# A change to a kernel

A Trainium2 kernel in Tile. Each change is traced through the code before it is run; then its result is given, and at the end why.

## The inputs

From the reference program:

~~~python
kernel_name = 'mk_gnn_resnorm_d1_gnn_r8_a28e6c'
def setup_inputs(seed: int=0):
    np.random.seed(seed)
    _w = jnp.asarray
    def _rec_inputs():
        import jax
        import jax.numpy as jnp
        _gk = jax.random.key(seed)
        x = -0.0005121 + 1.001 * jax.random.normal(jax.random.fold_in(_gk, 1), (6250, 64), jnp.float32)
        src = jax.random.randint(jax.random.fold_in(_gk, 2), (200000,), 0, 6250, jnp.int32)
        dst = jax.random.randint(jax.random.fold_in(_gk, 3), (200000,), 0, 6250, jnp.int32)
        _o = jnp.argsort(dst, stable=True)
        src = src[_o]
        dst = dst[_o]
        edge_attr_32 = 0.000196303 + 1.00016 * jax.random.normal(jax.random.fold_in(_gk, 11), (200000, 32), jnp.float32)
        edge_attr_9 = 1.05584e-05 + 1.00008 * jax.random.normal(jax.random.fold_in(_gk, 12), (200000, 9), jnp.float32)
        node_vec = 0.00452826 + 1.00397 * jax.random.normal(jax.random.fold_in(_gk, 14), (6250,), jnp.float32)
        return (x, src, dst, edge_attr_32, edge_attr_9, node_vec)
    x, src, dst, edge_attr_32, edge_attr_9, node_vec = _rec_inputs()
    def _L0_gnn_setup():
        import jax, jax.numpy as jnp
        import numpy as np
        N = 6250
        E = 100000
        F = 64
        M = 9
        D = 32
        H = 64
        AVG_DEG = E / N
        key = jax.random.key(seed)
        ks = jax.random.split(key, 14)
        features = jax.random.normal(ks[0], (N, F), jnp.float32)
        edge_index = jax.random.randint(ks[1], (2, E), 0, N)
        edge_attr = jax.random.normal(ks[2], (E, D), jnp.float32)
        edge_sh = jax.random.normal(ks[3], (E, M), jnp.float32)
        c_noise = jax.random.normal(ks[4], (N,), jnp.float32)
        W1 = jax.random.normal(ks[5], (D, H), jnp.float32) / np.sqrt(D)
        b1 = jnp.zeros((H,), jnp.float32)
        W2 = jax.random.normal(ks[6], (H, M), jnp.float32) / np.sqrt(H)
        b2 = jnp.zeros((M,), jnp.float32)
        W_tp = jax.random.normal(ks[7], (F, M, F), jnp.float32) / np.sqrt(F * M)
        Wn1 = jax.random.normal(ks[8], (1, H), jnp.float32)
        bn1 = jnp.zeros((H,), jnp.float32)
        Wn2 = jax.random.normal(ks[9], (H, 2 * F), jnp.float32) / np.sqrt(H)
        bn2 = jnp.zeros((2 * F,), jnp.float32)
        return dict(features=features, edge_index=edge_index, edge_attr=edge_attr, edge_sh=edge_sh, c_noise=c_noise, W1=W1, b1=b1, W2=W2, b2=b2, W_tp=W_tp, Wn1=Wn1, bn1=bn1, Wn2=Wn2, bn2=bn2)
    _L0_gnn_all = _L0_gnn_setup()
    _L0_gnn_in = {k: v for k, v in _L0_gnn_all.items() if k in ('W1', 'b1', 'W2', 'b2', 'W_tp', 'Wn1', 'bn1', 'Wn2', 'bn2')}
    del _L0_gnn_all
    return {'x': x, 'src': src, 'dst': dst, 'edge_attr_32': edge_attr_32, 'edge_attr_9': edge_attr_9, 'node_vec': node_vec, 'L0_gnn_W1': _L0_gnn_in['W1'], 'L0_gnn_b1': _L0_gnn_in['b1'], 'L0_gnn_W2': _L0_gnn_in['W2'], 'L0_gnn_b2': _L0_gnn_in['b2'], 'L0_gnn_W_tp': _L0_gnn_in['W_tp'], 'L0_gnn_Wn1': _L0_gnn_in['Wn1'], 'L0_gnn_bn1': _L0_gnn_in['bn1'], 'L0_gnn_Wn2': _L0_gnn_in['Wn2'], 'L0_gnn_bn2': _L0_gnn_in['bn2']}
~~~

## The kernel

This version passes the check below. Parts that the changes do not touch are left out, as marked.

~~~python
from contextlib import ExitStack
import concourse.bass as bass
import concourse.tile as tile
from concourse import mybir
from concourse._compat import with_exitstack
F32 = mybir.dt.float32
I32 = mybir.dt.int32
U8 = mybir.dt.uint8
F16 = mybir.dt.float16
F32R = mybir.dt.float32r
AF = mybir.ActivationFunctionType
ALU = mybir.AluOpType
AX = mybir.AxisListType
P = 128
N, F, M, D, H, E = 6250, 64, 9, 32, 64, 200000
NJ = 49
NPAD = P * NJ
NT = (E + P - 1) // P
KB = 16
NBLK = (NT + KB - 1) // KB
W = 7
KW = KB * W
ZT = 8
FB = 2
AHEAD = 5
LEAD = 2
LB = 2
Q = 5
J = 7
SPS = 4
SPG = range(7, NBLK, SPS)
SPR = P // SPS
EPS = 1e-5
KH = 8
NROW = NPAD + P
NACC = 4
def rows(ap, n):
    return bass.AP(tensor=ap.tensor, offset=ap.offset, ap=[[0, n]] + [list(s) for s in ap.ap])
def pair(q):
    return [g for g in (2 * q - 1, 2 * q) if 0 <= g < NBLK]
def picked(g):
    return Q - 2 if g in (0, NBLK - 1) else Q - (g % 40 != 30)
def tiles(g):
    return min(KB, NT - g * KB)
def even(pool, p, n, dt, **kw):
    per = 32
    return pool.tile([p, -(-n // per) * per], dt, **kw)[:, 0:n]
@with_exitstack
def gnn_resnorm_kernel(ctx: ExitStack, tc: tile.TileContext, x, src, dst, dst_row, ea, sh, cn,
                       w1, b1, w2, b2, wtp, wn1, bn1, wn2, bn2, out):
    nc = tc.nc
    consts = ctx.enter_context(tc.tile_pool(name="consts", bufs=1))
    dram = ctx.enter_context(tc.tile_pool(name="dram", bufs=1, space=bass.MemoryType.DRAM))
    src_i = consts.tile([P, NBLK * KB], I32)
    dst_i = consts.tile([P, NBLK * KB], I32)
    w1bd = consts.tile([P, 2 * H], F32)
# ... lines 57 to 59 left out
    wtc2 = consts.tile([P, 5, F], F32)
    flag_i = even(consts, 1, 1, I32, name="flag_i")
    gam = consts.tile([P, NJ, F], F32)
    xb = consts.tile([P, NJ, F], F32)
    eps = even(consts, P, 1, F32, name="eps")
    with ExitStack() as fast:
        loads = fast.enter_context(tc.tile_pool(name="loads", bufs=3))
        work = fast.enter_context(tc.tile_pool(name="work", bufs=2))
        gath = fast.enter_context(tc.tile_pool(name="gath", bufs=AHEAD + 1))
        keep = fast.enter_context(tc.tile_pool(name="keep", bufs=1))
        psum = fast.enter_context(tc.tile_pool(name="psum", bufs=1, space=bass.MemoryType.PSUM))
        late = fast.enter_context(tc.tile_pool(name="late", bufs=2))
        pzw = [psum.tile([P, 4 * P], F32, tag=f"pz{i}", name=f"pzw{i}") for i in range(2)]
        pxw = [psum.tile([P, 4 * P], F32, tag=f"px{i}", name=f"pxw{i}") for i in range(3)]
        px_at, px_read, px_n = [0], [0], [2]
        def px_next():
            px_at[0] = (px_at[0] + 1) % px_n[0]
            return pxw[px_at[0]]
        def nk_p():
            return pxw[px_read[0]][:, 4 * P - 8:4 * P - 8 + J]
        def wi_p():
            return pxw[px_read[0]][:, 4 * P - 16:4 * P - 16 + W]
        hs, hs_dma = {}, {}
        due, read_by = {}, {}
        def room(g):
            hs[g] = gath.tile([P, KB, F], F32, tag="hs", name=f"hs{g}")
            hs_dma[g] = []
            due[g] = list(range(g * KB + (g in SPG), g * KB + tiles(g) - picked(g)))
        def gather(g, left=1, after=None):
            if g >= NBLK:
                return
            for k in range(-(-len(due[g]) // left)):
                t = due[g].pop(0)
                d = nc.gpsimd.indirect_dma_start(
                    out=hs[g][:, t - g * KB, :], out_offset=None, in_=x,
                    in_offset=bass.IndirectOffsetOnAxis(ap=src_i[:, t:t + 1], axis=0))
                if k == 0 and after is not None:
                    tc.add_manual_dep(d.ins, after.ins.name, mybir.DependencyInfo(
                        mybir.DependencyClass.Sync, mybir.DependencyReason.DATA), reason="its turn")
                hs_dma[g].append(d)
        row_a = keep.tile([len(SPG), P], I32)
        x8 = x.bitcast(U8).rearrange("n c -> (n c)")
        def load_rows(g, e0):
            _, vs = nc.values_load_multi_w_load_instructions(
                row_a[SPG.index(g):SPG.index(g) + 1, e0:e0 + SPR], engines=[mybir.EngineType.SP],
                min_val=0, max_val=4 * F * (NPAD - 1),
                skip_runtime_bounds_check_because="src is below N, as for the gathers")
            for k in range(SPR):
                nc.sync.dma_start(hs[g][e0 + k:e0 + k + 1, 0, :].bitcast(U8), x8[bass.ds(vs[k], 4 * F)].unsqueeze(0))
        pace = {}
        def beats(g, units):
            if g < NBLK:
                pace.update(g=g, done=0.0, every=units / max(1, len(due[g])))
                pace["next"] = pace["every"] / 2
        def beat(units, mm):
            if not pace:
                return
            pace["done"] += units
            while due[pace["g"]] and pace["done"] >= pace["next"]:
                gather(pace["g"], len(due[pace["g"]]), mm)
                pace["next"] += pace["every"]
        def beats_end():
            g = pace.pop("g", None)
            if g is not None and due[g]:
                gather(g)
            pace.clear()
        ident = keep.tile([P, P], F32)
        ident2 = keep.tile([P, F], F32)
        w2p = keep.tile([P, D], F32)
        b2c = even(keep, P, 1, F32, name="b2c")
        xs_w = keep.tile([P, 2 * NJ * F + 64], F32R)
# ... lines 131 to 133 left out
        nf = keep.tile([P, 2 * P], F32)
# ... lines 135 to 137 left out
        ztw = keep.tile([P, 4 * 5 * KB * 8], F32)
# ... lines 139 to 145 left out
        C = NBLK * Q
        jl = even(keep, P, C, F32, name="jl")
        kd = dram.tile([C, P], F16, name="kd")
        cn_d = dram.tile([P, NJ], F32, name="cn_d")
# ... lines 150 to 152 left out
        wn2a = keep.tile([H + 1, 2 * F], F32)
        ht = [keep.tile([H + 1, 4, P], F32, name=f"ht{k}") for k in range(2)]
# ... lines 155 to 159 left out
            def take():
                nc.vector.tensor_copy(s_f[:, 0:(g2 - g0) * Q].rearrange("p (g k) -> p g k", k=Q),
                                      src_i.rearrange("p (g k) -> p g k", k=KB)[:, g0:g2, KB - Q:])
                if g1 == NBLK:
                    nc.vector.tensor_copy(s_f[:, (g2 - g0) * Q:], src_i[:, NT - Q:NT])
# ... lines 165 to 176 left out
        def keys_turn(g0, kf, kt, p_kt=None):
            c0 = g0 * Q
            if p_kt is None:
                p_kt = psum.tile([P, 2, 4 * P], F32, tag="p1", name=f"p_kt{g0}")[:, 0, 0:P]
            nc.tensor.transpose(p_kt[0:KC * Q], kf, ident)
            nc.scalar.copy(kt[0:KC * Q], p_kt[0:KC * Q])
            return lambda: nc.sync.dma_start(kd[c0:c0 + KC * Q, :], kt[0:KC * Q])
        def relative(k0, k1):
            nc.vector.tensor_sub(rel[:, k0:k1], dst_i[:, k0:k1], row_r[:, k0:k1])
            if k1 == NBLK * KB:
                nc.vector.memset(rel[:, NT:], 0.0)
                if E % P:
                    nc.vector.memset(rel[E % P:, NT - 1:NT], 0.0)
        row_r = gam.rearrange("p j f -> p (j f)")[:, NBLK * KB:2 * NBLK * KB].bitcast(I32)
        KC = (NBLK - LB) // -(-(NBLK - LB) * Q // P)
        KN = 10 * KB
        def setup(temp):
# ... lines 194 to 212 left out
            first_i = temp.tile([NBLK, KB], I32)
            cn_j = temp.tile([NJ, P], F32)
            def loads_behind(x_read):
                d = nc.sync.dma_start(src_i[:, AHEAD * KB:], src[:, AHEAD * KB:])
                tc.add_manual_dep(d.ins, x_read.ins.name, mybir.DependencyInfo(
# ... lines 218 to 231 left out
            lo_i = temp.tile([P, NBLK], I32)
            nc.gpsimd.iota(lo_i, pattern=[[P, NBLK // 2], [P, 2]], base=-P, channel_multiplier=0)
            n_i = temp.tile([P, 2 * P], I32)
            nc.gpsimd.iota(n_i, pattern=[[1, 2 * P]], base=0, channel_multiplier=0)
            sel_i = temp.tile([P, P], I32)
            nc.gpsimd.iota(sel_i, pattern=[[1, P]], base=0, channel_multiplier=-W)
            p_i = temp.tile([P, 1], I32)
            nc.gpsimd.iota(p_i, pattern=[[1, 1]], base=0, channel_multiplier=1)
            nk_i = temp.tile([P, J], I32)
# ... lines 241 to 245 left out
            pf = temp.tile([P, 1], F32)
# ... lines 247 to 251 left out
            ones = temp.tile([P, P], F32)
            nc.vector.memset(ones, 1.0)
            sel_a = temp.tile([P, P], F32)
            nc.vector.tensor_scalar(sel_a[0:KB], sel_i[0:KB], -0.5, None, op0=ALU.is_gt)
            sel = temp.tile([P, P], F32)
            nc.vector.scalar_tensor_tensor(sel[0:KB], sel_i[0:KB], W - 0.5, sel_a[0:KB],
                                           op0=ALU.is_lt, op1=ALU.mult)
            one = temp.tile([1, 1], F32)
            nc.vector.memset(one, 0.0)
            def keys_first(g, kf, pk, act=False):
                pk_t[g] = pk
                spread = []
                for t in range(picked(g)):
# ... lines 265 to 267 left out
                    if act:
                        nc.scalar.mul(dg, ident, kf[:, c:c + 1])
                    else:
                        nc.vector.tensor_scalar(dg, ident, kf[:, c:c + 1], None, op0=ALU.mult)
                    spread.append(lambda t=t, dg=dg: nc.tensor.matmul(pk_t[g][:, t, :], ones, dg,
# ... lines 273 to 275 left out
            def high(h):
                return nc.scalar.copy(xs[0][:, h], xh[h])
            def low(h):
                nc.vector.tensor_sub(xs[1][:, h], xh[h], xs[0][:, h].bitcast(F32))
# ... lines 280 to 282 left out
            pk_0 = psum.tile([P, 2, 2 * P], F32, tag="s", name="pk_0").rearrange("p s e -> p (s e)")
# ... lines 284 to 300 left out
            def numbers(k):
                nc.scalar.copy(pxw[k][:, 4 * P - 8:4 * P - 8 + J], nk)
                nc.scalar.copy(pxw[k][:, 4 * P - 16:4 * P - 16 + W], wi)
            pick(0, 0, [spread[0:2], [lambda: hidden(0)], spread[2:4]])
            gather(1, 3, read_by[0, 0])
            first_t = temp.tile([NBLK, KB], F32)
            nc.scalar.copy(first_t, first_i)
            pw_i = temp.tile([P, 1], I32)
            nc.vector.tensor_scalar(pw_i, pf, 147.0, None, op0=ALU.mult)
            nc.vector.tensor_scalar(pw_i, pw_i, 10, None, op0=ALU.logical_shift_right)
            pw = temp.tile([P, 1], F32)
# ... lines 312 to 314 left out
            row_f = temp.tile([P, len(SPG)], F32)
            nc.vector.tensor_scalar(row_f, src_i[:, SPG[0] * KB:NBLK * KB:SPS * KB], 4.0 * F, None, op0=ALU.mult)
            pick(0, 1)
            gather(1, 2, read_by[0, 1])
            p_row = pzw[0][0:len(SPG), 0:P]
# ... lines 320 to 326 left out
            cn_s = temp.tile([P, NJ], F32)
            nc.scalar.copy(cn_s, p_cn)
            nc.sync.dma_start(cn_d, cn_s)
            second(0)
            numbers(0)
            hots(1, 0, 1)
            kb = [ztw[:, k * P:k * P + KC * Q] for k in range(6)]
            for f in keys_of(LB, LB + KC, kb):
                f()
            pick(0, 2)
            gather(1, 1, read_by[0, 2])
            numbers(1)
# ... lines 339 to 342 left out
            kt = temp.tile([P, P], F16)
            def keys_out():
                keys_turn(LB, kb[0], kt, pzw[1][:, 0:P])()
            pick(1, 0, [[lambda: None] * 3 + [keys_out]])
            gather(2, 4, read_by[1, 0])
            load_keys(LB)
# ... lines 349 to 355 left out
            nc.sync.dma_start(b2r, rows(b2, P))
            for f in weights(0):
                f()
            nc.vector.memset(wtc2[F:P, 4], 0.0)
            zero = temp.tile([P, 1], F32)
# ... lines 361 to 363 left out
            hots(1, 2, 3)
            pick(1, 1)
            gather(2, 3, read_by[1, 1])
            second(1)
            windows(0)
            hots(1, 3, Q)
            numbers(2)
            pick(1, 2)
            gather(2, 2, read_by[1, 2])
            px_n[0] = 3
# ... lines 374 to 376 left out
            hots(2, 0, 1)
            for f in weights(1):
                f()
            hots(2, 1, 2)
            pick(1, 3)
            gather(2, 1, read_by[1, 3])
            relative(2 * KB, KN)
# ... lines 384 to 389 left out
        def reach(k):
            if k < 2:
                nc.vector.tensor_reduce(ext[:, k:k + 1], rel, AX.X, (ALU.max, ALU.min)[k])
                return
            at = late.tile([KB, NBLK], F32, tag="at", name="at", bufs=1)
            nc.vector.tensor_sub(at, first_f, lo[0:KB])
            nc.vector.memset(bad, 0.0)
            for i, op in enumerate((ALU.max, ALU.min)):
                nc.vector.tensor_reduce(ext[0:KB, 2 + i:3 + i], at, AX.X, op)
            for i, (n, lim, op) in enumerate(((P, W - 0.5, ALU.is_gt), (P, -0.5, ALU.is_lt),
                                              (KB, 2 * P - W + 0.5, ALU.is_gt), (KB, -0.5, ALU.is_lt))):
                nc.vector.tensor_scalar(bad[0:n, i:i + 1], ext[0:n, i:i + 1], lim, None, op0=op)
        def reach_all(p_bad):
            nc.tensor.matmul(p_bad, nf[:, 1:2], bad, start=True, stop=True)
            n_bad = late.tile([1, 1], F32, tag="nb", name="n_bad", bufs=1)
            def count():
                nc.vector.tensor_reduce(n_bad, p_bad, AX.X, ALU.add)
                nc.vector.tensor_copy(flag_i, n_bad)
            return count
        cb = {}
        def gate_load(j0):
            nj = min(4, NJ - j0)
            cb[j0] = loads.tile([H, 4, P], F32, tag="cb", name=f"cb{j0}", bufs=2)
            nc.sync.dma_start(cb[j0][:, :nj].rearrange("h j p -> h (j p)"), rows(cn_v[j0 * P:(j0 + nj) * P], H))
        def gate_hidden(j0):
            nj = min(4, NJ - j0)
            nc.scalar.activation(ht[j0 // 4 % 2][0:H, :nj], cb.pop(j0)[:, :nj], AF.Silu, bias=bn1c, scale=wn1c)
        def gate(j, pe):
            nc.vector.tensor_scalar(gam[:, j, :], pe[:, 0:F], 1.0, 0.25, op0=ALU.add, op1=ALU.mult)
            nc.vector.tensor_add(xb[:, j, :], xb[:, j, :], pe[:, F:2 * F])
# ... lines 420 to 422 left out
        def finish(j0, j1, sums):
            y = late.tile([P, j1 - j0, F], F32, tag="y", name=f"y{j0}")
            middle, end = finish_nodes(nc, late, eps, sums, y, gam[:, j0:j1, :], xb[:, j0:j1, :], j0)
            def store():
                o = end()
                stores.append(lambda: nc.sync.dma_start(out_v[:, j0:j1, :], o))
            ends.extend([middle, store])
        def finish_block(j, sums):
            y = late.tile([P, 1, F], F32, tag="y", name=f"y{j}")[:, 0]
            st = late.tile([P, 6], F32, tag="sq", name=f"st{j}")
            mv = late.tile([P, 2], F32, tag="mean", name=f"mv{j}")
            var = late.tile([P, 1], F32, tag="var", name=f"var{j}")
            def first():
                nc.vector.tensor_mul(y, sums, gam[:, j])
                nc.vector.tensor_add(y, y, xb[:, j])
            def spread():
                nc.vector.bn_stats(st, y)
                nc.vector.bn_aggr(mv, st)
                nc.scalar.activation(var, mv[:, 1:2], AF.Sqrt, bias=eps)
            def end():
                nc.vector.reciprocal(var, var)
                o = late.tile([P, 1, F], F32, tag="o", name=f"o{j}")
                nc.vector.tensor_scalar(o[:, 0], y, mv[:, 0:1], var, op0=ALU.subtract, op1=ALU.mult)
                nc.sync.dma_start(out_v[:, j:j + 1, :], o)
            return first, spread, end
        ea_t, sh_t, oh_t, kr_t, st, a, zs = {}, {}, {}, {}, {}, {}, {}
        def load(g):
            n = min(LB, NBLK - g)
            e = loads.tile([P, LB, KB * P // 4], F32, tag="ea", name=f"ea{g}")
            s = loads.tile([P, LB, KB, M], F32, tag="sh", name=f"sh{g}")
# ... lines 453 to 455 left out
            def part(a0, a1):
                nc.sync.dma_start(e[:, a0:a1, :], ea[g + a0:g + a1].rearrange("g p c -> p g c"))
            def rest():
                nc.sync.dma_start(s[:, :n].rearrange("p g k m -> p g (k m)"), sh[g:g + n].rearrange("g p c -> p g c"))
# ... lines 460 to 464 left out
        def near(g):
            n = min(LB, NBLK - g)
            o = loads.tile([P, LB * KB, W], F32, tag="oh", name=f"oh{g}")
            nc.vector.tensor_tensor(
                o[:, :n * KB, :], rel[:, g * KB:(g + n) * KB].unsqueeze(2).to_broadcast([P, n * KB, W]),
                (wi_p() if g > 2 else wi)[:, None, :].to_broadcast([P, n * KB, W]), op=ALU.is_equal)
            for i in range(n):
                oh_t[g + i] = o[:, i * KB:(i + 1) * KB, :]
        def load_keys(g):
            n = min(LB, NBLK - g)
            kr = loads.tile([P, LB, Q, P], F16, tag="kr", name=f"kr{g}", bufs=2)
            nc.sync.dma_start(kr[:, 0:n].rearrange("p g t e -> p (g t e)"),
                              rows(kd[g * Q:(g + n) * Q, :].rearrange("c e -> (c e)"), P))
            for i in range(n):
                kr_t[g + i] = kr[:, i, Q - picked(g + i):, :]
        p1_t = {}
        def hidden(g, act=True, beside=None):
            e = ea_t.pop(g)
            p1 = psum.tile([P, 2, 4 * P], F32, tag="p1", name=f"p1_{g}")
            p1_t[g] = p1
            if beside:
                beside(p1[:, :, 2 * P:])
            half = [p1[:, 0, 0:2 * P], p1[:, 1, 0:2 * P], pzw[0][:, 2 * P:], pzw[1][:, 2 * P:]]
            for s in range(2):
                for q in range(4):
                    mm = nc.tensor.matmul(half[q][s * H:(s + 1) * H].rearrange("p (c t e) -> p c t e", c=4, t=2),
                                     w1bd[q * D:(q + 1) * D, (q % 2) * H:(q % 2 + 1) * H],
                                     e[q * D:(q + 1) * D].rearrange("p (s t c e) -> p s c t e", s=2, t=2, c=4)[:, s],
                                     start=True, stop=True)
            beat(4.5, mm)
            st[g] = work.tile([P, 4, 2 * P], F32, tag="st", name=f"st{g}")
            if act:
                hidden_act(g)
        def hidden_act(g, parts=(0, 1, 2)):
            if 0 in parts:
                nc.scalar.activation(st[g][:, 0:2], p1_t.pop(g)[:, :, 0:2 * P], AF.Silu, bias=b1c)
            for q in range(2):
                if q + 1 not in parts:
                    continue
                nc.scalar.activation(st[g][:, 2 + q], pzw[q][:, 2 * P:], AF.Silu, bias=b1c)
        p2, p2s = {}, {}
        def second(g):
            s = st.pop(g)
            p2[g] = psum.tile([P, 2, 2 * P], F32, tag="s", name=f"p2_{g}")
            for c in range(KB // 4):
                mm = nc.tensor.matmul(p2[g][c * D:(c + 1) * D, 0, :].rearrange("p (q e) -> p q e", q=4), w2p,
                                 s[:, :, c * 2 * D:(c + 1) * 2 * D], start=True, stop=True)
            beat(3.4, mm)
            p2s[g] = work.tile([P, 2 * P], F32, tag="p2s", name=f"p2s{g}")
            nc.scalar.activation(p2s[g], p2[g][:, 0, :], AF.Identity, bias=b2c)
        def weights(g):
            p, v = p2.pop(g), p2s.pop(g)
            def part():
                nc.vector.transpose(p[:, 1, :], v)
                sw = p[:, 0, 0:KB * M].rearrange("p (t m) -> p t m", m=M)
                sh = sh_t.pop(g)
                for i in range(2):
                    nc.vector.tensor_mul(
                        sw.rearrange("p (q s t) m -> p q s t m", s=2, t=2)[:, :, i],
                        p[:, 1, :].rearrange("p (q t d) -> p q t d", q=4, t=2)[:, :, :, i * M:(i + 1) * M],
                        sh.rearrange("p (q s t) m -> p q s t m", s=2, t=2)[:, :, i])
                a[g] = work.tile([P, KB, M, W], F32, tag="a", name=f"a{g}")
                nc.vector.tensor_mul(a[g], oh_t.pop(g)[:, :, None, :].to_broadcast([P, KB, M, W]),
                                     sw.unsqueeze(3).to_broadcast([P, KB, M, W]))
            return [part]
        hot_k = {}
        pk_t = {}
        def hots(g, t0, t1):
            n_p = nk if g in pk_t else nk_p()
            for t in range(t0, min(t1, picked(g))):
                hot_k[g, t] = late.tile([P, J, P], F32R, tag="hot_k", name=f"hot_k{g}_{t}", bufs=7)
                keys = pk_t[g] if g in pk_t else kr_t[g]
                nc.vector.tensor_tensor(hot_k[g, t], keys[:, t, None, :].to_broadcast([P, J, P]),
                                        n_p.unsqueeze(2).to_broadcast([P, J, P]), op=ALU.is_equal)
        def pick(g, t, other=()):
            other = [f for fs in other for f in fs]
            q = picked(g) if g < NBLK else 0
            if t >= q:
                for f in other:
                    f()
                return
            px = px_next()[:, 0:F * J].rearrange("p (f l) -> p f l", l=J)
            for h in range(J):
                for i in range(2):
                    mm = nc.tensor.matmul(px.rearrange("p f l -> p (f l)"), hot_k[g, t][:, h, :],
                                     xs[i][:, h].rearrange("p f l -> p (f l)"),
                                     start=(h == 0 and i == 0), stop=(h == J - 1 and i == 1))
                    if i == 1 and other:
                        other.pop(0)()
                    beat(1, mm)
            for f in other:
                f()
            xm = late.tile([P, F, J], F32, tag="xm", name=f"xm{g}_{t}")
            c = (g + 1) * Q - q + t
            nc.vector.scalar_tensor_tensor(xm, li[:, None, :].to_broadcast([P, F, J]), jl[:, c:c + 1], px,
                                           op0=ALU.is_equal, op1=ALU.mult)
            px_read[0] = px_at[0]
            read_by[g, t] = nc.vector.tensor_reduce(hs[g][:, tiles(g) - q + t, :], xm, AX.X, ALU.add)
        def sums(g):
            z = zs[g] = zt[:, g % 4]
            if tiles(g) < KB:
                nc.vector.memset(z[:, :, tiles(g):, :], 0.0)
            return z
        def windows(g, k0s=None, last=None):
            nk = tiles(g)
            end = g == NBLK - 1
            hsg, ag = hs[g], a[g]
            z = zs[g] if g in zs else sums(g)
            for k0 in range(0, nk, ZT) if k0s is None else k0s:
                n = min(ZT, nk - k0)
                k1 = 0
                if last is not None:
                    n, k1 = (n, n - 1) if last else (n - 1, 0)
                pz = [pzw[k0 // ZT][:, 0:ZT // 2 * M * W].rearrange("p (k m w) -> p k m w", m=M, w=W)] * 2
                if end and last is not False:
                    pe = px_next()[:, 0:ZT // 2 * M * W].rearrange("p (k m w) -> p k m w", m=M, w=W)
                    pz = [pe if last else pz[0], pe]
                for k in range(k1, n):
                    v = k % 2
                    mm = nc.tensor.matmul(pz[v][v * F:(v + 1) * F, k // 2].rearrange("p m w -> p (m w)"),
                                          hsg[:, k0 + k, :], ag[:, k0 + k].rearrange("p m w -> p (m w)"),
                                          start=True, stop=True)
                    if k % 4 == 3:
                        beat(3.3, mm)
                    if k0 + k == 0:
                        for d in hs_dma.pop(g)[(g not in SPG):]:
                            tc.add_manual_dep(mm.ins, d.ins.name, mybir.DependencyInfo(
                                mybir.DependencyClass.Sync, mybir.DependencyReason.DATA), reason="rows of the group")
                for v in range(2):
                    for h in range(2):
                        k = k1 + (v - k1) % 2
                        if k >= n:
                            continue
                        copy = nc.vector.tensor_copy if last is False else nc.scalar.copy
                        copy(
                            z[h * F:(h + 1) * F, 0:5 - h, k0 + k:k0 + n:2, :].rearrange("p m k w -> p k m w"),
                            pz[v][v * F:(v + 1) * F, k // 2:(n + 1 - v) // 2, h:M:2, :])
        r, hot, carry, yt = {}, {}, {}, {}
        def halves(q, pr):
            n = len(pair(q))
            r[q] = work.tile([KW, 2, 2, F], F32R, tag="r", name=f"r{q}")
            nc.scalar.copy(r[q][:, 0:n, 0], pr)
            nc.vector.tensor_sub(r[q][:, 0:n, 1], pr, r[q][:, 0:n, 0].bitcast(F32))
            marks(q)
        def marks(q):
            for g in pair(q):
                if g in hot:
                    continue
                hot[g] = work.tile([KW, 2 * P], F32R, tag="c", name=f"c{g}")
                nc.vector.tensor_scalar(hot[g], nf[0:KW], nid[0:KW, g:g + 1], None, op0=ALU.is_equal)
        def project(q, pt=None):
            gs = pair(q)
            z = [zs.pop(g).rearrange("p c k w -> p c (k w)") for g in gs]
            if len(gs) == 1:
                pr = pt[0:KW, 0:F]
                for c in range(5):
                    nc.tensor.matmul(pr, z[0][:, c], wtc2[:, c, :], start=(c == 0), stop=(c == 4))
                return lambda: halves(q, pr.unsqueeze(1)), None
            if pt is None:
                pt = psum.tile([P, 2, 4 * P], F32, tag="p1", name=f"pt{q}")[:, 0, 0:KW]
            for c in range(5):
                for h in range(2):
                    mm = nc.tensor.matmul(pt[h * F:(h + 1) * F], wtc2[:, c, :], z[h][:, c], start=(c == 0), stop=(c == 4))
            beat(12, mm)
            rt = work.tile([P, KW], F32, tag="rt", name=f"rt{q}")
            def turn(rp):
                nc.tensor.transpose(rp, rt, ident)
                return lambda: halves(q, rp.rearrange("p (g f) -> p g f", g=2))
            return lambda: nc.scalar.copy(rt, pt), turn
        def place(q, pd):
            gs = pair(q)
            def part(k):
                nc.tensor.matmul(pd, r[q][:, k].rearrange("p s f -> p (s f)"), hot.pop(gs[k]),
                                 start=(k == 0), stop=(k == len(gs) - 1))
                if k == len(gs) - 1:
                    r.pop(q)
                    if q < NJ:
                        carry[q] = work.tile([P, P], F32, tag="carry", name=f"carry{q}")
                        nc.scalar.copy(carry[q], pd[:, P:2 * P])
                    if q > 0:
                        yt[q - 1] = work.tile([P, P], F32, tag="yt", name=f"yt{q}", bufs=3)
                        nc.vector.tensor_add(yt[q - 1], pd[:, 0:P], carry.pop(q - 1))
            return [lambda k=k: part(k) for k in range(len(gs))]
        def bring(j0, j1, py):
            return [lambda j=j: nc.tensor.matmul(py[:, j - j0], yt.pop(j), ident2, start=True, stop=True)
                    for j in range(j0, j1)]
        ps_t = {}
        turns = {}
        def nodes(i):
            if i == NBLK - 2:
                return place(i // 2 - 1, ps_t.pop(i)[:, 0])
            if i % 2 == 0 or i < 3:
                return []
            return place((i - 3) // 2, psum.tile([P, 2, 2 * P], F32, tag="s", name=f"ps{i}")[:, 0])
        def middle(i):
            j = i - 2
            q = (i - 6) // 2
            soon, reads, late_pu = [], [], []
            def beside(pu):
                if 0 <= j < NJ:
                    nc.tensor.matmul(pu[:, 0, 0:P], ht[j // 4 % 2][:, j % 4], wn2a, start=True, stop=True)
                    soon.append(lambda: gate(j, pu[:, 0, 0:P]))
                if i == 60:
                    reads.append(reach_all(pu[0:1, 1, P:P + 4]))
                if i % 2 == 1:
                    late_pu.append(pu[:, 0, P:P + KW])
                elif i - 1 in turns:
                    turn = turns.pop(i - 1)
                    if turn:
                        reads.append(turn(pu[0:KW, 0, P:2 * P]))
                if i % 2 == 0 and q >= 0 and q % FB == FB - 1:
                    py = pu[:, 1, 0:P].rearrange("p (j f) -> p j f", f=F)
                    for f in bring(q + 1 - FB, q + 1, py):
                        f()
                    reads.append(lambda: finish(q + 1 - FB, q + 1, py))
            hidden(i + 2, act=False, beside=beside)
            second(i + 1)
            hidden_act(i + 2)
            for f in soon:
                f()
            def projected():
                for pu in late_pu:
                    read, turns[i] = project(i // 2, pu)
                    read()
            return reads, projected
        def late_turn(i, q):
            ps_t[i] = psum.tile([P, 2, 2 * P], F32, tag="s", name=f"ps{i}")
            read = turns.pop(i - 1)(ps_t[i][0:KW, 1, 0:P])
            py = ps_t[i][:, 1, P:].rearrange("p (j f) -> p j f", f=F)
            for f in bring(q - 1, q + 1, py):
                f()
            read()
            finish(q - 1, q + 1, py)
        with tc.manual_schedule(), tc.tile_pool(name="temp", bufs=1) as temp:
            kb, kt = setup(temp)
            more_of = {2: keys_of(LB + KC, LB + 2 * KC, kb), 4: keys_of(LB + 2 * KC, LB + 3 * KC, kb),
                       8: keys_of(LB + 3 * KC, NBLK, kb),
                       6: [lambda k=k: relative(KN + k, min(KN + k + 352, NBLK * KB))
                           for k in range(0, NBLK * KB - KN, 352)]}
            tables = []
            for i in range(1, NBLK):
                if i + AHEAD < NBLK:
                    room(i + AHEAD)
                if i % LB == 0 and i + LB < NBLK:
                    near(i + LB)
                if i % LB == 1 and i + 1 + LB < NBLK:
                    load(i + 1 + LB)
                    load_keys(i + 1 + LB)
                if i % 4 == 3 and i + 1 < NJ:
                    gate_load(i + 1)
                for g in SPG:
                    if AHEAD - SPS < g - i <= AHEAD:
                        load_rows(g, (AHEAD - g + i) * SPR)
                while tables:
                    tables.pop()()
                while stores:
                    stores.pop(0)()
                beats(i + LEAD, 2 * J * picked(i + 1) + (21 if i % 2 == 0 else 33))
                more = []
                if i + 2 < NBLK:
                    more = [lambda: hots(i + 2, 0, 2)]
                pick(i + 1, 0, [nodes(i), more])
                if i + 2 < NBLK:
                    hots(i + 2, 2, 3)
                if 56 <= i <= 58:
                    reach(i - 56)
                if i == NBLK - 2:
                    break
                reads, projected = middle(i)
                if i % 4 == 1 and i - 1 < NJ:
                    gate_hidden(i - 1)
                pick(i + 1, 1, [weights(i + 1)])
                windows(i)
                for f in reads:
                    f()
                beside = more_of.pop(i, [])
                n = -(-len(beside) // (Q - 1))
                for t in range(2, Q + 1):
                    for f in beside[(t - 2) * n:(t - 1) * n]:
                        f()
                    if i + 2 < NBLK and t < Q:
                        hots(i + 2, t + 1, t + 2)
                    if t < Q:
                        pick(i + 1, t)
                    if t == 2:
                        projected()
                    if t == 2 and i == NBLK - 3:
                        late_turn(i + 1, NBLK // 2 - 4)
                    if t in (2, 3) and ends:
                        ends.pop(0)()
                beats_end()
                if i in (3, 5, 9):
                    tables.append(keys_turn(LB + KC * min((i - 1) // 2, 3), kb[0], kt))
            g = NBLK - 1
            q = NJ - 1
            second(g)
            nc.scalar.activation(root, eps, AF.Sqrt)
            windows(g - 1)
            pick(g, 1, [weights(g)])
            py = psum.tile([P, 1, F], F32, tag="s", name="py_l")
            for f in bring(q - 2, q - 1, py):
                f()
            finish(q - 2, q - 1, py)
            ends.pop(0)()
            sums(g)
            pt = psum.tile([P, 2, 4 * P], F32, tag="p1", name=f"pt{q}")
            read, turn = project(q, pt[:, 0, 0:KW])
            read()
            pick(g, 2, [[lambda: None] * 5 + [lambda: turn(pt[0:KW, 1, 0:P])()], ends])
            while stores:
                stores.pop(0)()
            py = psum.tile([P, 2, F], F32, tag="s", name="py")
            py = [py[:, b] for b in range(2)]
            def direct(b):
                if b == 0:
                    nc.tensor.matmul(py[0], carry.pop(q - 1), ident2, start=True, stop=False)
                for k, h in enumerate(pair(q)):
                    for s in range(2):
                        nc.tensor.matmul(py[b], hot[h][:, b * P:(b + 1) * P], r[q][:, k, s],
                                         start=(b == 1 and k == 0 and s == 0), stop=(b == 0 and k == 1 and s == 1))
            pick(g, 3)
            windows(g, [0])
            windows(g, [ZT], last=False)
            direct(0)
            windows(g, [ZT], last=True)
            direct(1)
            marks(NJ)
            bad_n = nc.values_load(flag_i[0:1, 0:1], min_val=0, max_val=4 * P,
                                   skip_runtime_bounds_check_because="a count of at most 4 P")
            z = zs.pop(g).rearrange("p c k w -> p c (k w)")
            pr = psum.tile([P, 2, 4 * P], F32, tag="p1", name="pr_n")
            for c in range(5):
                for k0, k1 in ((0, F), (F, KW)):
                    nc.tensor.matmul(pr[k0:k1, 0, 0:F], z[:, c, k0:k1], wtc2[:, c, :], start=(c == 0), stop=(c == 4))
            blocks = [finish_block(q - 1 + b, py[b]) for b in range(2)]
            blocks[0][0]()
            last = work.tile([KW, F], F32, tag="rt", name="last")
            nc.vector.tensor_copy(last, pr[0:KW, 0, 0:F])
            nc.tensor.matmul(py[1], hot[g][:, 0:P].bitcast(F32), last, start=False, stop=True)
            blocks[0][1]()
            blocks[1][0]()
            blocks[1][1]()
            for b in range(2):
                blocks[b][2]()
    with tc.If(bad_n > 0, label="general"):
        general_path(tc, dram, x, dst_row, ea, sh, src_i, dst_i, w1bd, b1c, w2bd, b2r, wtc2,
                     gam, xb, eps, out)
def finish_nodes(nc, work, eps, sums, y, gam, xb, tag):
    n = y.shape[1]
    nc.vector.tensor_mul(y, sums, gam)
    var = work.tile([P, n], F32, tag="var", name=f"var{tag}")
    def middle():
        nc.vector.tensor_add(y, y, xb)
        mean = work.tile([P, n], F32, tag="mean", name=f"mean{tag}")
        nc.vector.tensor_reduce(mean, y, AX.X, ALU.add)
        nc.vector.tensor_scalar(mean, mean, 1.0 / F, None, op0=ALU.mult)
        nc.vector.tensor_sub(y, y, mean.unsqueeze(2).to_broadcast([P, n, F]))
        sq = work.tile([P, n, F], F32, tag="sq", name=f"sq{tag}")
        nc.vector.tensor_mul(sq, y, y)
        nc.vector.tensor_reduce(var, sq, AX.X, ALU.add)
        nc.scalar.activation(var, var, AF.Sqrt, bias=eps, scale=1.0 / F)
    def end():
        nc.vector.reciprocal(var, var)
        o = work.tile([P, n, F], F32, tag="o", name=f"o{tag}")
        nc.vector.tensor_mul(o, y, var.unsqueeze(2).to_broadcast([P, n, F]))
        return o
    return middle, end
def general_path(tc, dram, x, dst_row, ea, sh, src_i, dst_i, w1bd, b1c, w2bd, b2r, wtc,
                 gam, xb, eps, out):
    nc = tc.nc
    with ExitStack() as ctx:
        loads = ctx.enter_context(tc.tile_pool(name="g_loads", bufs=2))
        work = ctx.enter_context(tc.tile_pool(name="g_work", bufs=1))
        keep = ctx.enter_context(tc.tile_pool(name="g_keep", bufs=1))
        psum = ctx.enter_context(tc.tile_pool(name="g_psum", bufs=1, space=bass.MemoryType.PSUM))
        jp = keep.tile([P, P], I32)
        nc.gpsimd.iota(jp, pattern=[[1, P]], base=0, channel_multiplier=-1)
        before = keep.tile([P, P], F32)
        nc.vector.tensor_scalar(before, jp, 0.0, None, op0=ALU.is_lt)
        spare_i = keep.tile([P, 1], I32)
        nc.gpsimd.iota(spare_i, pattern=[[1, 1]], base=NPAD, channel_multiplier=1)
        spare = keep.tile([P, 1], F32)
        nc.vector.tensor_copy(spare, spare_i)
        dst_f = keep.tile([P, NBLK * KB], F32)
        nc.vector.tensor_copy(dst_f, dst_i)
        to_spare = keep.tile([P, NBLK * KB], F32)
        nc.vector.tensor_scalar(to_spare, dst_f, -1.0, spare, op0=ALU.mult, op1=ALU.add)
        zero = work.tile([P, NROW * F // P], F32, tag="outer", name="zero")
        nc.vector.memset(zero, 0.0)
        acc = []
        for r in range(NACC):
            a = dram.tile([NROW, F], F32, name=f"acc{r}")
            nc.gpsimd.dma_start(a.rearrange("(p j) f -> p (j f)", p=P), zero)
            acc.append(a)
        for b in range(NBLK):
            c0 = b * KB
            nk = min(KB, NT - c0)
            ea_t = loads.tile([P, KB * P // 4], F32, tag="ea", name=f"g_ea{b}")
            nc.gpsimd.dma_start(ea_t, ea[b])
            sh_t = loads.tile([P, KB, M], F32, tag="sh", name=f"g_sh{b}")
            nc.gpsimd.dma_start(sh_t, sh[b].rearrange("p (k m) -> p k m", m=M))
            db = loads.tile([P, KB, P], I32, tag="db", name=f"g_db{b}", bufs=1)
            nc.gpsimd.dma_start(db.rearrange("p k e -> p (k e)"), rows(dst_row[b], P))
            st = []
            for i in range(2):
                p1 = psum.tile([P, KB * P // 4], F32, tag="mlp1", name=f"g_p1_{b}_{i}")
                nc.tensor.matmul(p1, w1bd[i * 64:(i + 1) * 64, :], ea_t[i * 64:(i + 1) * 64, :],
                                 start=True, stop=True)
                s = work.tile([P, KB * P // 4], F32, tag=f"st{i}", name=f"g_st{b}_{i}")
                nc.scalar.activation(s, p1, AF.Silu, bias=b1c)
                st.append(s)
            p2 = psum.tile([P, KB, M], F32, tag="mlp2", name=f"g_p2_{b}")
            for i in range(2):
                for c in range(KB // 4):
                    nc.tensor.matmul(p2.rearrange("p (i s c) m -> p i s c m", i=2, s=2)[:, i, :, c, :],
                                     st[i][:, c * P:(c + 1) * P], w2bd,
                                     start=True, stop=True)
            sw = work.tile([P, KB, M], F32, tag="sw", name=f"g_sw{b}")
            nc.vector.tensor_add(sw, p2, b2r[:, None, :].to_broadcast([P, KB, M]))
            nc.vector.tensor_mul(sw, sw, sh_t)
            same = work.tile([P, KB, P], F32, tag="same", name=f"g_same{b}")
            nc.vector.tensor_tensor(same, db, dst_i[:, c0:c0 + KB].unsqueeze(2).to_broadcast([P, KB, P]),
                                    op=ALU.is_equal)
            earlier = work.tile([P, KB, P], F32, tag="earlier", name=f"g_earlier{b}")
            nc.vector.tensor_mul(earlier, same, before[:, None, :].to_broadcast([P, KB, P]))
            cnt = work.tile([P, KB], F32, tag="cnt", name=f"g_cnt{b}")
            nc.vector.tensor_reduce(cnt, earlier, AX.X, ALU.max)
            off = work.tile([P, KB], F32, tag="off", name=f"g_off{b}")
            nc.vector.tensor_mul(off, cnt, to_spare[:, c0:c0 + KB])
            row = work.tile([P, KB], I32, tag="row", name=f"g_row{b}", bufs=2)
            nc.vector.tensor_add(row, off, dst_f[:, c0:c0 + KB])
            for h0 in range(0, nk, KH):
                i = (c0 + h0) // KH
                kh = min(KH, nk - h0)
                hsi = loads.tile([P, KH, F], F32, tag="hs", name=f"g_hs{i}")
                for k in range(kh):
                    t = c0 + h0 + k
                    nc.gpsimd.indirect_dma_start(
                        out=hsi[:, k, :], out_offset=None, in_=x,
                        in_offset=bass.IndirectOffsetOnAxis(ap=src_i[:, t:t + 1], axis=0))
                u = work.tile([P, KH, M, F], F32, tag="outer", name=f"g_u{i}")
                for k in range(0, kh, 4):
                    n = min(4, kh - k)
                    nc.vector.tensor_mul(
                        u[:, k:k + n],
                        hsi[:, k:k + n, None, :].to_broadcast([P, n, M, F]),
                        sw[:, h0 + k:h0 + k + n, :].unsqueeze(3).to_broadcast([P, n, M, F]))
                pm = psum.tile([P, KH, F], F32, tag="pm", name=f"g_pm{i}", bufs=2)
                for k in range(kh):
                    pz = psum.tile([P, 8, P], F32, tag="pz", name=f"g_pz{i}_{k}", bufs=2)
                    for c in range(4):
                        nc.tensor.matmul(pz[:, c, :], u[:, k, 2 * c:2 * c + 2, :], same[:, h0 + k, :],
                                         start=True, stop=True)
                    nc.tensor.matmul(pz[0:F, 4, :], u[:, k, M - 1, :], same[:, h0 + k, :],
                                     start=True, stop=True)
                    z = work.tile([P, 5, P], F32, tag="z", name=f"g_z{i}_{k}", bufs=2)
                    nc.scalar.copy(z[:, 0:4, :], pz[:, 0:4, :])
                    nc.vector.tensor_copy(z[0:F, 4, :], pz[0:F, 4, :])
                    for c in range(4):
                        nc.tensor.matmul(pm[:, k, :], z[:, c, :], wtc[:, c, :], start=(c == 0), stop=False)
                    nc.tensor.matmul(pm[:, k, :], z[0:F, 4, :], wtc[0:F, 4, :], start=False, stop=True)
                msg = work.tile([P, KH, F], F32, tag="msg", name=f"g_msg{i}", bufs=2)
                nc.scalar.copy(msg[:, :kh, :], pm[:, :kh, :])
                for k in range(kh):
                    nc.gpsimd.indirect_dma_start(
                        out=acc[k % NACC], in_=msg[:, k, :], in_offset=None,
                        out_offset=bass.IndirectOffsetOnAxis(ap=row[:, h0 + k:h0 + k + 1], axis=0),
                        compute_op=ALU.add)
        JC = 7
        out_v = out.rearrange("(j p) f -> p j f", p=P)
        acc_v = [a[0:NPAD, :].rearrange("(j p) f -> p j f", p=P) for a in acc]
        for j0 in range(0, NJ, JC):
            js = slice(j0, j0 + JC)
            a = [work.tile([P, JC, F], F32, tag=f"a{r}", name=f"g_a{r}_{j0}") for r in range(NACC)]
            for r in range(NACC):
                nc.gpsimd.dma_start(a[r], acc_v[r][:, js, :])
            nc.vector.tensor_add(a[0], a[0], a[1])
            nc.vector.tensor_add(a[2], a[2], a[3])
            nc.vector.tensor_add(a[0], a[0], a[2])
            middle, end = finish_nodes(nc, work, eps, a[0], a[0], gam[:, js, :], xb[:, js, :], f"g{j0}")
            middle()
            nc.gpsimd.dma_start(out_v[:, js, :], end())
_INS = ['x', 'src', 'dst', 'dst_row', 'ea', 'sh', 'cn', 'w1', 'b1', 'w2', 'b2', 'wtp',
        'wn1', 'bn1', 'wn2', 'bn2']
def kernel(x, src, dst, edge_attr_32, edge_attr_9, node_vec, L0_gnn_W1, L0_gnn_b1, L0_gnn_W2,
           L0_gnn_b2, L0_gnn_W_tp, L0_gnn_Wn1, L0_gnn_bn1, L0_gnn_Wn2, L0_gnn_bn2):
    import numpy as np
    import concourse.bacc as bacc
    from concourse.bass_utils import run_bass_kernel_spmd as run
    def padded(a, n, fill=0):
        a = np.asarray(a)
        p = np.full((n,) + a.shape[1:], fill, a.dtype)
        p[:a.shape[0]] = a
        return p
# ... lines 959 to 975 left out
    for name in _INS:
        a = np.ascontiguousarray(lay[name])
        arrays[f"in_{name}_dram"] = a
        args.append(nc.dram_tensor(f"in_{name}_dram", a.shape, mybir.dt.from_np(a.dtype),
                                   kind="ExternalInput").ap())
    args.append(nc.dram_tensor("out_dram", (NPAD, F), F32, kind="ExternalOutput").ap())
# ... lines 982 to 986 left out
~~~

## The check

Each version is built for the chip and then run in the instruction-level simulator with its race detector on. The run must end, and the outputs must be finite and agree with the reference within bounds. A version can fail by a data race, a semaphore race, a deadlock, NaN or inf, wrong values, a read of memory that it has not written, or a refusal by the build. The simulator fills memory that was never written with NaN and refuses most reads of bytes that still belong to an earlier tile. Tile gives a tile its slot at its first write; tiles of one tag take their slots in the order in which the code first writes them, while other ready work may be reordered; a deadlock over slots is found when the kernel is built.

## Change 1, to the kernel above

~~~diff
--- before.py
+++ after.py
@@ -678,11 +678,11 @@
                         f()
                     reads.append(lambda: finish(q + 1 - FB, q + 1, py))
             hidden(i + 2, act=False, beside=beside)
-            second(i + 1)
             hidden_act(i + 2)
             for f in soon:
                 f()
             def projected():
+                second(i + 1)
                 for pu in late_pu:
                     read, turns[i] = project(i // 2, pu)
                     read()
@@ -733,7 +733,7 @@
                 reads, projected = middle(i)
                 if i % 4 == 1 and i - 1 < NJ:
                     gate_hidden(i - 1)
-                pick(i + 1, 1, [weights(i + 1)])
+                pick(i + 1, 1)
                 windows(i)
                 for f in reads:
                     f()
@@ -745,7 +745,7 @@
                     if i + 2 < NBLK and t < Q:
                         hots(i + 2, t + 1, t + 2)
                     if t < Q:
-                        pick(i + 1, t)
+                        pick(i + 1, t, [weights(i + 1)] if t == 3 else [])
                     if t == 2:
                         projected()
                     if t == 2 and i == NBLK - 3:
~~~

### Trace

1. The diff, hunk by hunk.
   - Hunk 1 moves `second(i + 1)` out of the body of `middle`, where it stood before `hidden_act(i + 2)`, to the head of `projected`. It touches `st` (work pool, 2 slots), PSUM tag `s` (`p2_{g}`) and `p2s`.
   - Hunk 2 removes `weights(i + 1)` from `pick(i + 1, 1, ...)`.
   - Hunk 3 puts `weights(i + 1)` into `pick(i + 1, t, ...)` at t == 3. It touches `p2`, `p2s`, `sh_t`, `oh_t` and `a`.

2. Hunk 1, the `st` slots. Does `st[i+2]` overwrite `st[i+1]` before the late `second(i+1)` reads it? At i=1, `hidden_act(3)` writes `st3` while `st2` is live. With `work` at `bufs=2`, `st3` takes the slot of `st1`, whose reader `second(1)` ran in setup. At i=2, `st4` takes the slot of `st2`, read by `second(2)` in `projected` at i=1. Two slots suffice on every trip; closed by `tc.tile_pool(name="work", bufs=2)`.

3. Is `projected()` called on every trip? `for t in range(2, Q + 1)` with Q=5 reaches t=2, and `if t == 2: projected()` is unconditional there. On even i, `late_pu` is empty, but `second` stands before that loop, so it still runs.

4. Hunks 2 and 3: does `weights` always run, and after `second`? At t=3, `if t < Q` holds. For g = i+1 from 2 to 96, `picked(g)` is 4, or 5 for g=30 and 70. So t=3 issues matmuls and pops the callback. `p2` and `p2s` were set at t=2. The next reader of `a[i+1]` is `windows(i+1)` one trip later. `a` has two slots, and `a[i+1]` replaces `a[i-1]`, read by `windows(i-1)`. Closed.

5. PSUM tag `s`. The pool is `tc.tile_pool(name="psum", bufs=1, ...)`, and neither `p2_{g}` nor `ps{i}` overrides it, so all tiles of that tag share one slot. The interval from the first write of `p2_{i+1}` to its last access now runs from t=2 to t=3. Any other tag-`s` tile first written in that interval is suspect.

6. Ordinary trips. At i=3, `nodes(3)` makes `ps3` inside `pick(4, 0)`; `place` reads it there through `carry` and `yt`. `p2_4` follows at t=2 and is used up at t=3. At i=4, `nodes` returns an empty list; at i=5, `ps5` comes after `weights(5)`, which ran on the trip before. `finish` of even trips reads `py` inside the `p1` tile, not tag `s`. Middle trips close.

7. The last full trip. NT = ceil(200000/128) = 1563 and NBLK = 98. The loop breaks at i=96, so the last `middle` is at i=95 = NBLK-3. In the t=2 pass the order is now:
   - `pick(96, 2)`.
   - `projected()`: `second(96)` first writes `p2_96` in the sole `s` slot; then `project(47, pu)` sets `turns[95]`.
   - `if t == 2 and i == NBLK - 3: late_turn(i + 1, ...)`, making `ps_t[96]` under tag `s`, first written by `nc.tensor.transpose(rp, rt, ident)`.

   Only in the next pass, t=3, does `weights(96)` run `nc.vector.transpose(p[:, 1, :], v)` and the two multiplies on `p2_96`.

8. Can `ps96` take its slot? It needs `p2_96` released, and a release depends on all accessors, the Vector work of `weights(96)` included. That work is issued later. Between the two, `late_turn` issues `read()`, that is `halves`, with `nc.vector.tensor_sub(r[q][:, 0:n, 1], pr, ...)` reading `ps96`, and `finish`, with `nc.vector.tensor_mul(y, sums, gam)` on `py` in the same tile. Both Vector instructions need Tensor results in `ps96`. The code runs inside `with tc.manual_schedule()`, so its written order is taken as the order on each engine; the Trainium skill states the VectorE queue is strict FIFO.

   The cycle: the Tensor transpose into `ps96` waits for `weights(96)` on Vector; `weights(96)` stands behind `halves` on Vector; `halves` waits for that transpose. Formerly `weights(96)` was issued in `pick(96, 1)`, ahead of `late_turn`, so the slot was free.

9. Could anything part the cycle? No second `s` slot exists: `pz0`, `pz1` and `px0` to `px2` take five banks, `p1` two and `s` one, filling all eight. `weights(96)` does not itself depend on `ps96`, so a scheduler free to hoist it would escape, but the manual schedule speaks against that.

10. Remaining places. After the loop, `second(97)` and `weights(97)` are untouched, and `st[97]` was written at i=95. `sh_t` and `oh_t` are popped once each. Parts of `load` are left out, and nothing here rests on them. No other fault precedes the slot cycle, which a build must meet. The forecast is a deadlock over the single `s` slot at i=95, between `p2_96` and `ps96`.

Verdict before the run: it deadlocks (chance of passing: 5 in 100).

### Result

The version deadlocked.

~~~text
DeadlockException: Deadlock detected!
Tile ps96_27166 (needed by I-27167, InstMatmult from kernel.py::631) is waiting for a slot of tag 's' of pool 'psum' (bufs=1); all of that tag's slots are held by p2_96_27141.
If the tiles on a line above must be live at the same time, raise bufs= for their tag or give some of them another tag.
  line 982, in kernel: with tile.TileContext(nc) as tc:
~~~

## Trying a fix

Step 8 found it: `ps96`, first written by the transpose of `late_turn` at t == 2, waits for the one `s` slot (`bufs=1`) that `p2_96` holds until `weights(96)` at t == 3. The repair issues `late_turn` at t == 3, after that pass's `pick`.

~~~diff
--- before.py
+++ after.py
@@ -749,5 +749,5 @@
                     if t == 2:
                         projected()
-                    if t == 2 and i == NBLK - 3:
+                    if t == 3 and i == NBLK - 3:
                         late_turn(i + 1, NBLK // 2 - 4)
                     if t in (2, 3) and ends:
~~~

Since `picked(96)` is 4, `pick(96, 3)` issues `weights(96)` before `ps96` is written, and `turns[95]` still waits from t == 2. The new risk is `ends`: only one entry of `finish(44, 46)` is popped at i=95, so its store closure runs after `finish(46, 47)`. Two `y` slots hold `y44` and `y46`, and `pick(97, 2)` runs the remaining closures in order. No PSUM is added, so passing is likely. Chance of passing: 89 in 100.

The patched version passed the check.

The pass confirms that `late_turn` after the t == 3 `pick` clears the slot wait; the patched version was not run on a chip. The patch cures the fault for the check and keeps all of the change. It gives up one pass of distance between `late_turn` and `nodes(96)`, and moves the closures of `finish` later. Leaving `second` and `weights` at their old places on trip i=95 alone is another place to mend, untested.

## Why change 1 failed

The deciding rule comes from the message and the code: a tile of a one-slot tag gets the slot only after the last access of the tile that holds it, so that access must not stand, in its engine's order, behind an instruction that waits for the new tile. Here the accesses of `weights(96)` stood behind `halves`, which reads `ps96`, on Vector. Before the change, `pick(i + 1, 1, [weights(i + 1)])` stood ahead of `late_turn` and protected the same lines.

On a chip. The build stops while the instructions are being ordered, so no program exists and nothing reaches a chip.

The trace in hindsight. The forecast was right, by the right cause. Steps 7 and 8 decided it. The counts hold: 1563 tiles, 98 blocks, break at i=96, five banks plus two plus one making eight. Step 4's "5 for g=30 and 70" is right by `picked`, and g=0 and 97 give 3, outside its range. Two details are false, and neither touches the verdict: at i=3 step 6 has `place` go through `yt`, but there q is 0 and `if q > 0` skips it, so only `carry` reads `ps3`; and step 7 counts two multiplies on `p2_96`, but the third, which writes `a[g]`, reads `sw` in the same tile and is its last access. The result settles step 9's doubt whether a scheduler might hoist `weights(96)`: it did not. That the written order holds on each engine under `manual_schedule` was an assumption about the builder, which the result bears out, though the message prints only the slot wait and not the Vector half of the cycle. Step 2 takes `second(1)` to run in `setup`, which is printed, but the calls of `hidden(1)` and `hidden(2)` likely stand in left-out lines; the verdict does not rest on them. No second fault was named, and the patched version showed none.

To carry over. When the last access of a tile is moved later, list the tiles of the same tag that are first written between the tile's first write and that access, above all in branches taken on one late trip, such as `i == NBLK - 3`. With one slot the first of them waits for the access; with n slots one of them waits only while all of that tag's slots are held. The wait is a deadlock only if the access in turn stands behind, or depends on, something that waits for that tile.
